# A change to a kernel

A Trainium2 kernel in raw Bass. Each change is traced through the code before it is run; then its result is given, and at the end why.

## The inputs

From the reference program:

~~~python
kernel_name = 'mk_gnn_resnorm_d4_gnn_r32_eda0b3'
~~~

The reference program's inputs, by name, type and shape:

~~~text
x: float32 [3125, 64]
src: int32 [100000]
dst: int32 [100000]
edge_attr_16: float32 [100000, 16]
edge_attr_64: float32 [100000, 64]
edge_attr_9: float32 [100000, 9]
edge_type_64: int32 [100000]
edge_weight1: float32 [100000, 1]
L0_gnn_W_l: float32 [64, 64]
L0_gnn_b_l: float32 [64]
L0_gnn_W_r: float32 [64, 64]
L0_gnn_b_r: float32 [64]
L0_gnn_W_e: float32 [16, 64]
L0_gnn_att: float32 [4, 16]
L0_gnn_bias: float32 [64]
L0_gnn_gamma: float32 [64]
L0_gnn_beta: float32 [64]
L1_gnn_Wq: float32 [64, 128]
L1_gnn_Cqk: float32 [64, 9, 128]
L1_gnn_Cv: float32 [64, 9, 128]
L1_gnn_k_w1: float32 [64, 64]
L1_gnn_k_b1: float32 [64]
L1_gnn_k_w2: float32 [64, 128]
L1_gnn_k_b2: float32 [128]
L1_gnn_v_w1: float32 [64, 64]
L1_gnn_v_b1: float32 [64]
L1_gnn_v_w2: float32 [64, 128]
L1_gnn_v_b2: float32 [128]
L1_gnn_W_out: float32 [128, 64]
L1_gnn_W_self: float32 [64, 64]
L1_gnn_gamma: float32 [64]
L1_gnn_beta: float32 [64]
L2_gnn_Wq: float32 [64, 64]
L2_gnn_bq: float32 [64]
L2_gnn_Wk: float32 [64, 64]
L2_gnn_bk: float32 [64]
L2_gnn_Wv: float32 [64, 64]
L2_gnn_bv: float32 [64]
L2_gnn_Wo: float32 [64, 64]
L2_gnn_bo: float32 [64]
L2_gnn_Wf: float32 [64, 64]
L2_gnn_bf: float32 [64]
L2_gnn_gamma: float32 [64]
L2_gnn_beta: float32 [64]
L3_gnn_basis: float32 [64, 64, 64]
L3_gnn_comp: float32 [64, 64]
L3_gnn_bias: float32 [64]
L3_gnn_res_w: float32 [64, 64]
L3_gnn_res_b: float32 [64]
L3_gnn_gamma: float32 [64]
L3_gnn_beta: float32 [64]
~~~

## The kernel

This version passes the check below. Parts that the changes do not touch are left out, as marked.

~~~python
import concourse.bass as bass
from concourse import mybir
from contextlib import ExitStack
F32 = mybir.dt.float32
I32 = mybir.dt.int32
BF16 = mybir.dt.bfloat16
F32R = mybir.dt.float32r
U16 = mybir.dt.uint16
ALU = mybir.AluOpType
ACT = mybir.ActivationFunctionType
AX = mybir.AxisListType
NODES, EDGES, D = 3125, 100000, 64
# ... lines 13 to 16 left out
C = 8
# ... lines 18 to 23 left out
HEADS = [4, 8, 4, 4]
SUMS = [68, 136, 68, 64]
ROW = [s + h for s, h in zip(SUMS, HEADS)]
# ... lines 27 to 71 left out
def graph_kernel(nc, x, dst_shifted, src, ea16t, ea64t, ea9t, etype, ew, src8, type8, w64, we8, cfix, w1, w2, b1, b2, wout, vecs, basis,
# ... lines 73 to 93 left out
    with top:
        def sb(name, shape, dt=F32, ctx=top):
            return ctx.enter_context(nc.sbuf_tensor(unique(name), shape, dt))
# ... lines 97 to 103 left out
        IDENT = sb("IDENT", [P, P])
# ... lines 105 to 174 left out
        with ExitStack() as ctx:
# ... lines 176 to 198 left out
            with nc.Block() as block:
# ... lines 200 to 231 left out
                def _(pool):
                    nc.gpsimd.memset(ONES[:, :], 1.0).then_inc(consts, 1)
                    nc.gpsimd.memset(IDENT[:, :], 0.0).then_inc(consts, 1)
                    nc.gpsimd.iota(TH[:, :], [[1, KT]], base=0, channel_multiplier=K).then_inc(consts, 1)
                    pool.wait_ge(consts, 3)
                    nc.gpsimd.affine_select(out=IDENT[:, :], in_=IDENT[:, :], compare_op=ALU.not_equal, fill=1.0,
# ... lines 238 to 251 left out
                def _(v):
# ... lines 253 to 257 left out
                    nc.vector.tensor_tensor(FD[:, :, :], IDENT[:, :].unsqueeze(2).to_broadcast([P, P, 2]),
# ... lines 259 to 310 left out
                def _(pe):
# ... lines 312 to 315 left out
                    nc.tensor.transpose(PR[0][0:64, 0:64], wcol("res_w"), IDENT[0:64, 0:64]).then_inc(tposed, 1)
                    nc.tensor.transpose(PR[1][0:64, 0:64], wcol("comp"), IDENT[0:64, 0:64]).then_inc(tposed, 1)
        def project(weights, n_out, biases, tables, keep, spread_at=None, spread_tab=spread, width=64, relations=None, pieces=None):
            per = 512 // n_out
            units = [(k, min(per, K - k)) for k in range(0, K, per)]
            with ExitStack() as ctx:
# ... lines 322 to 345 left out
                with nc.Block() as block:
                    @block.tensor
                    def _(pe):
                        for g, (k0, m) in enumerate(GROUPS):
                            if g >= 2:
                                pe.wait_ge(t_copied, g - 1)
                            for c in range(m):
                                last = nc.tensor.transpose(PT[g % 2][0:64, c * P:(c + 1) * P], X[:, k0 + c, :],
                                                           IDENT[:, :])
# ... lines 355 to 458 left out
        def project_relations(WHI, WLO, SRC_X, XG, xg_in):
            with ExitStack() as ctx:
# ... lines 461 to 477 left out
                with nc.Block() as block:
# ... lines 479 to 492 left out
                    def _(pe):
                        def turn(g):
# ... lines 495 to 502 left out
                            for c in range(m):
                                last = nc.tensor.transpose(
                                    PT[g % 2][:, c * P:(c + 1) * P],
                                    XX[:, k0 + c, :, :].rearrange("p a f -> p (a f)"), IDENT[:, :])
# ... lines 507 to 543 left out
                        for u in range(0, K * 8, 2):
                            k, g = u // 8, u % 8
                            act.wait_ge(m_done, u + 1)
                            if k >= 3 and g == 0:
                                act.wait_ge(stored[k % 3], 32 * (k // 3))
                            nc.scalar.activation(YS[k % 3][:, g * 512:(g + 1) * 512], PO[u % 6][:, :], ACT.Copy)\
                              .then_inc(act_copied, 1)
                            if g == 2 and k in TURN_AT:
                                high(TURN_AT[k])
                    @block.vector
                    def _(v):
                        def split(g):
                            k0, m = GROUPS[g]
                            v.wait_ge(t_high, g + 1)
                            lo = XT2[64:128, k0 * P:(k0 + m) * P]
                            nc.vector.tensor_tensor(lo, PT[g % 2][64:128, 0:m * P], lo.bitcast(F32),
                                                    ALU.subtract).then_inc(t_split, 1)
                        for a in range(2):
                            nc.vector.tensor_copy(XX[:, 0:4, a, :], X[:, 0:4, :]).then_inc(first_doubled, 1)
                        split(0)
                        split(1)
                        for u in range(1, K * 8, 2):
                            k, g = u // 8, u % 8
                            v.wait_ge(m_done, u + 1)
                            if k >= 3 and g == 1:
                                v.wait_ge(stored[k % 3], 32 * (k // 3))
                            nc.vector.tensor_copy(YS[k % 3][:, g * 512:(g + 1) * 512], PO[u % 6][:, :])\
                              .then_inc(dve_copied, 1)
                            if g == 5 and k in TURN_AT:
                                split(TURN_AT[k])
                        for r in range(4):
                            m = min(8 * r + 8, K) - 8 * r
                            v.wait_ge(res_done, r + 1)
                            nc.vector.tensor_tensor(
                                KEEP[:, 8 * r:8 * r + m, :], PT[r % 2][:, 0:m * 64].rearrange("p (k n) -> p k n", k=m),
                                vec("res_b").unsqueeze(1).to_broadcast([P, m, 64]), ALU.add).then_inc(res_copied, 1)
                        v.wait_ge(res_copied, 4)
                        nc.vector.tensor_scalar(KEEP[:, :, :], KEEP[:, :, :], 0.0, None, ALU.max)\
                          .then_inc(res_copied, 1)
                    @block.sync
                    def _(sp):
                        sp.dma_start(x3_tab.rearrange("(p k) f -> p k f", k=K), X[:, :, :]).then_inc(x_stored, 16)
                        sp.dma_start(SRC_X[:, :], src).then_inc(src_in, 16)
                        for k in range(K):
                            for half in range(2):
                                sp.wait_ge(act_copied, 4 * k + 2 * half + 2)
                                sp.wait_ge(dve_copied, 4 * k + 2 * half + 2)
                                part = slice(RELS * 32 * half, RELS * 32 * (half + 1))
                                sp.dma_start(rel_v[k, :, part], YS[k % 3][:, part]).then_inc(stored[k % 3], 16)
                        for b in range(3):
                            sp.wait_ge(stored[b], 32 * len(range(b, K, 3)))
        def row_view(tab, t):
            return tab.rearrange("(p j) f -> p j f", j=J)[:, bass.ds(t * C, C), :]
        def before(n, b):
            return n - (1 - b)
        class Edges:
            def __init__(self, ctx, layer, tables, indices, deep=2):
                self.layer, self.tables, self.indices, self.deep = layer, tables, indices, deep
                self.H, self.R = HEADS[layer], SUMS[layer]
                self.FE = self.H * CH
                self.weights = self.R > self.FE
                self.running_max = layer < 2
                self.ctx = ctx
                self.N_READY = (10, 8, 7, 7)[layer] + deep - 2
                H, R = self.H, self.R
                self.MS = [SC[b][:, R:R + H, :] for b in range(2)]
                self.IDX = {n: self.pair(f"IDX_{n}", [P, C], I32) for n in indices}
                self.G = [self.several(f"G{g}", [P, C, w]) for g, (_, w, _) in enumerate(tables)]
                if layer == 0:
                    turns = ctx.enter_context(nc.psum_tensor(unique("TURNS"), [P, 1024], F32))
                    rows_of = lambda n: turns[:, 0:n * (1 + C)].rearrange("p (r j) -> p r j", j=1 + C)
                    self.MSG, self.XI = rows_of(R), [rows_of(64)] * 2
                else:
                    self.MSG = (self.wide("MSG", R) if layer > 1 else sb("MSG", [P, R, 1 + C], F32, ctx))
                if layer == 1:
                    decays = ctx.enter_context(nc.psum_tensor(unique("DECAYS"), [P, 1024], F32))
                    self.DEC = [decays[:, 0:112 * (1 + C)].rearrange("p (r j) -> p r j", j=1 + C),
                                sb("DEC_REST", [P, R - 112, 1 + C], F32, ctx)]
                else:
                    self.DEC = self.pair("DEC", [P, R, 1 + C])
# ... lines 624 to 629 stand in the diff
                    self.EX = self.pair("EX", [P, 2, H, C])
                self.ARG = sb("ARG", [P, 2, H, C], F32, ctx)
                self.LG = sb("LG", [P, H, 1 + C], F32, ctx)
                self.BR = sb("BR", [P, H, 1 + C], F32, ctx)
                if layer != 1:
                    self.T1 = sb("T1", [P, C, self.FE], F32, ctx)
                self.idx_in = [self.sem(f"idx_in{b}") for b in range(2)]
                self.attr_in, self.stored = ([self.sem(f"{name}{d}") for d in range(deep)] for name in ("attr_in", "stored"))
                self.rows_in = [[self.sem(f"rows{g}_in{d}") for d in range(deep)] for g in range(len(tables))]
                self.ready, self.a_steps, self.b_steps = self.sem("ready"), self.sem("a_steps"), self.sem("b_steps")
                self.args_ready, self.exps_ready = self.sem("args_ready"), self.sem("exps_ready")
                self.decays_ready, self.scanned = self.sem("decays_ready"), self.sem("scanned")
                self.max_carried = self.sem("max_carried")
                if layer == 2:
                    self.sent = self.sem("sent")
                self.copied_out, self.weighted = self.sem("copied_out"), self.sem("weighted")
                if layer in (0, 2):
                    self.RAW = self.several("RAW", [P, C, 64])
                    if layer == 0:
                        self.XE = self.pair("XE", [P, 64, 1 + C])
                    else:
                        self.XI = self.pair("XI", [P, 64, 1 + C])
                        rows_and_factors = ctx.enter_context(nc.psum_tensor(unique("XE"), [P, 1024], F32))
                        self.XE = [rows_and_factors[:, 0:64 * (1 + C)].rearrange("p (f j) -> p f j", j=1 + C)] * 2
                        self.EX = [rows_and_factors[:, 640 + 64 * b:704 + 64 * b]
                                   .rearrange("p (a h j) -> p a h j", a=2, h=H) for b in range(2)]
                    self.HOLD = self.pair("HOLD", [P, 64, 1 + C]) if layer == 0 else self.DEC
                    self.FIRST = sb("FIRST", [P, 64], F32, ctx)
                    self.raw_in = [self.sem(f"raw_in{d}") for d in range(deep)]
                    self.raw_turned, self.held, self.expanded = (self.sem("raw_turned"), self.sem("held"),
                                                                 self.sem("expanded"))
                    self.x_steps, self.first_in = self.sem("x_steps"), self.sem("first_in")
            def sem(self, name):
                return phase_semaphore(name)
            def pair(self, name, shape, dt=F32):
                return [sb(f"{name}{b}", shape, dt, self.ctx) for b in range(2)]
            def several(self, name, shape, dt=F32):
                return [sb(f"{name}{d}", shape, dt, self.ctx) for d in range(self.deep)]
            def place(self, t, n, b):
                return (b, n) if self.deep == 2 else (t % self.deep, t // self.deep)
            def wide(self, name, rows):
                two_banks = self.ctx.enter_context(nc.psum_tensor(unique(name), [P, 1024], F32))
                return two_banks[:, 0:rows * (1 + C)].rearrange("p (r j) -> p r j", j=1 + C)
            def bank(self, name):
                return self.ctx.enter_context(nc.psum_tensor(unique(name), [P, 512], F32))
            def constants(self, eng):
                fills = [(SC[1][:, 0:self.R, :], 0.0), (self.MS[1], NEG), (self.BR[:, :, :], NEG)]
                if self.running_max:
                    fills += [(self.LG[:, :, 0:1], NEG)]
                fills += [(self.DEC[b][:, :, :], 0.0) for b in range(2)]
                if self.layer == 0:
                    fills += [(self.HOLD[b][:, :, :], 0.0) for b in range(2)]
                fills += [(self.OUT[d][:, :, self.R:], 0.0) for d in range(self.deep)]
                for ap, value in fills:
                    eng.memset(ap, value).then_inc(self.ready, 1)
                assert len(fills) == self.N_READY, len(fills)
            def first_rows(self, pool, table):
                pool.indirect_dma_start(out=self.FIRST[:, :], out_offset=None, in_=table,
                                        in_offset=bass.IndirectOffsetOnAxis(ap=FIRST_DST[:, 0:1], axis=0))\
                    .then_inc(self.first_in, 16)
            def load_spread(self, sp, t, n, b, first):
                d = self.place(t, n, b)[0]
                if not first:
                    wait(sp, self.raw_turned, t + 1 - self.deep)
                sp.dma_start(self.RAW[d][:, :, :], row_view(spread, t)).then_inc(self.raw_in[d], 16)
            def turn(self, act, t, n, b, first):
                d, m = self.place(t, n, b)
                wait(act, self.raw_in[d], (m + 1) * 16)
                if not first:
                    if self.layer == 0:
                        wait(act, self.expanded, t)
                        wait(act, self.scanned, t - 1)
                    else:
                        wait(act, self.expanded, t - 1)
                if self.layer == 0:
                    if first:
                        wait(act, self.first_in, 16)
                    carry = self.FIRST[:, :].unsqueeze(2) if first else self.XE[1 - b][:, :, C:C + 1]
                    nc.scalar.activation(self.XI[b][:, :, 0:1], carry, ACT.Copy)
                elif first:
# ... lines 710 to 763 left out
            def maxima(self, v, st, t, n, b, first):
                nc_v, H, MS = nc.vector, self.H, self.MS
# ... lines 766 to 770 left out
                st.then(nc_v.tensor_tensor_scan(flat(MS[b][:, 0:H, :]), flat(self.BR[:, :, :]),
# ... lines 772 to 774 left out
                st.do(nc_v.tensor_tensor(self.ARG[:, 0, :, :], MS[b][:, 0:H, 0:C], MS[b][:, 0:H, 1:1 + C],
                                         ALU.subtract))
                st.then(nc_v.tensor_tensor(self.ARG[:, 1, :, :], self.LG[:, :, 1:1 + C], MS[b][:, 0:H, 1:1 + C],
# ... lines 778 to 780 left out
            def sums(self, v, t, n, b, first, rows, weight=None):
                H, FE, R = self.H, self.FE, self.R
# ... lines 783 to 786 left out
                if weight is None:
                    w = self.EX[b][:, 1, :, :].unsqueeze(2).to_broadcast([P, H, CH, C])
# ... lines 789 to 815 left out
            def factors(self, act, t, n, b, first):
                H, FE, R = self.H, self.FE, self.R
# ... lines 818 to 825 left out
                if self.running_max:
# ... lines 827 to 832 left out
                    nc.scalar.activation(self.DEC[b][:, 0:FE, 1:1 + C].rearrange("p (h c) j -> p h c j", c=CH),
                                         decay.unsqueeze(2).to_broadcast([P, H, CH, C]), ACT.Copy)\
# ... lines 835 to 855 left out
            def store_rows(self, act, t, n, b, early):
                R, H = self.R, self.H
# ... lines 858 to 861 left out
                WD = R + H if self.running_max else R
# ... lines 863 to 873 left out
        def edges_0(src_ap):
            with ExitStack() as ctx:
# ... lines 876 to 878 left out
                WE8 = sb("WE8", [P, C, 64], F32, ctx)
# ... lines 880 to 887 left out
                HID = ctx.enter_context(nc.psum_tensor(unique("HID"), [P, 1024], F32))
# ... lines 889 to 897 left out
                with nc.Block() as block:
                    @block.sync
                    def _(sp):
                        def load_weights():
                            sp.dma_start(WE8[:, :, :].rearrange("p j f -> p (j f)"), we8).then_inc(we_in, 16)
                            for ap, source in ((B1[:, :], b1), (W1[:, :], w1), (W2[:, :], w2), (B2F[:, :], b2)):
                                sp.dma_start(ap, source).then_inc(w_in, 16)
                        def split_bias():
                            wait(sp, b2_steps, 4)
                            for i, row in enumerate((B2HI, B2LO)):
                                for a in range(2):
                                    sp.dma_start(B2R[i:i + 1, a, :].bitcast(F32), row[:, :].bitcast(F32))\
                                      .then_inc(b2_in, 16)
                        def store_weights(t):
                            wait(sp, wkv_out, t * 2 + 2)
                            sp.dma_start(row_view(wkv_tab, t), WKV[t % 4][:, :, :]).then_inc(wkv_stored[t % 4], 16)
                        sp.dma_start(SRC[:, :], src_ap).then_inc(src_in, 16)
                        def step(t, n, b, first, last):
                            d = t % 4
                            e.load_spread(sp, t, n, b, first)
                            wait(sp, projected, t - 3)
                            sp.dma_start(ATTR_T[d][:, :], ea16t[bass.ds(t, 1), :, :].rearrange("a c p -> c (a p)"))\
                              .then_inc(e.attr_in[d], 16)
                            wait(sp, hidden, t - 3)
                            sp.dma_start(EAT[d][:, :], ea64t[bass.ds(t, 1), :, :].rearrange("a p n -> p (a n)"))\
                              .then_inc(eat_in[d], 16)
                            if first:
                                load_weights()
                            if t == 1:
                                split_bias()
                                wait(sp, zq_ready, 1)
                                sp.dma_start(row_view(spread_q, 0), ZQ[:, :, :]).then_inc(spread_q_zeroed, 16)
                            if not first:
                                sp.dma_start(row_view(spread_q, t), ZQ[:, :, :]).then_inc(spread_q_zeroed, 16)
                            if t % 8 == 0 and 0 < t <= 40:
                                null_carries(sp, 0, t // 8 - 1)
                            if t >= 6:
                                store_weights(t - 6)
                                e.send_rows(sp, t - 6)
                        all_chunks(step)
                        for t in range(NCH - 6, NCH):
                            store_weights(t)
                            e.send_rows(sp, t)
                        for d in range(4):
                            wait(sp, wkv_stored[d], len(range(d, NCH, 4)) * 16)
                        e.drain_stores(sp)
                        wait(sp, spread_q_zeroed, NCH * 16)
                    @block.gpsimd
                    def _(pool):
                        e.first_rows(pool, xr_tab)
                        wait(pool, src_in, 16)
                        for t in range(NCH):
                            e.gather(pool, t, C, SRC, e.weighted)
                    @block.tensor
                    def _(pe):
                        def hide(t, n, b, first):
                            d, m = e.place(t, n, b)
                            wait(pe, eat_in[d], (m + 1) * 16)
                            if not first:
                                wait(pe, rectified, t)
                            for a in range(2):
                                last = nc.tensor.matmul(HID[:, 512 * a:512 * a + 512], W1[64 * a:64 * a + 64, :],
                                                        EAT[d][64 * a:64 * a + 64, :], start=True, stop=True)
                            last.then_inc(hidden, 1)
                        def weigh(t, b, half, early):
                            if not early:
                                wait(pe, wkv_out, t * 2 + half)
                            if half == 0:
                                wait(pe, rectified, t + 1)
                            for i in range(2):
                                cc = 2 * half + i
                                nc.tensor.matmul(WK[:, 512 * i:512 * i + 512], ONER[:, :],
                                                 B2R[:, :, :].rearrange("p a n -> p (a n)"), start=True, stop=False)
                                for a in range(2):
                                    last = nc.tensor.matmul(WK[:, 512 * i + 256 * a:512 * i + 256 * a + 256],
                                                            HT[b][:, a, cc * P:(cc + 1) * P], W2[:, :],
                                                            start=False, stop=(a == 1))
                            last.then_inc(wkv_done, 1)
                        def project_attributes(t, n, b, first):
                            d, m = e.place(t, n, b)
                            wait(pe, e.attr_in[d], (m + 1) * 16)
                            if not first:
                                wait(pe, proj_used, t)
# ... lines 981 to 986 stand in the diff
                                project_attributes(0, 0, 0, True)
                                wait(pe, w_in, 16 * 4)
                                hide(0, 0, 0, True)
                                wait(pe, b2_in, 16 * 4)
                            weigh(t, b, 0, first)
                            if not last:
# ... lines 993 to 998 stand in the diff
                        wait(act, e.ready, e.N_READY)
                        def breaks(t):
                            nc.scalar.activation(e.BR[:, :, 1:1 + C], BREAK[:, t * C:t * C + C].unsqueeze(1)
                                                 .to_broadcast([P, 4, C]), ACT.Copy).then_inc(broken, 1)
                        breaks(0)
                        def rectify(t, b):
                            wait(act, hidden, t + 1)
                            if t >= 2:
                                wait(act, wkv_done, t * 2 - 2)
                            nc.scalar.activation(HT[b][:, :, :].rearrange("p a n -> p (a n)"), HID[:, :], ACT.Relu,
                                                 bias=B1[:, 0:1]).then_inc(rectified, 1)
                        def take_weights(t, n, b, half):
                            d, m = e.place(t, n, b)
                            if half == 0:
                                wait(act, wkv_stored[d], m * 16)
                            wait(act, wkv_done, t * 2 + half + 1)
                            nc.scalar.activation(WKV[d][:, 4 * half:4 * half + 4, :].rearrange("p c n -> p (c n)"),
                                                 WK[:, :], ACT.Copy).then_inc(wkv_out, 1)
                        def step(t, n, b, first, last):
                            if first:
                                e.turn(act, 0, 0, 0, True)
                                wait(act, w_in, 16 * 4)
                                rectify(0, 0)
                            if not last:
                                e.turn(act, t + 1, n + b, 1 - b, False)
                            if not first:
                                take_weights(t - 1, before(n, b), 1 - b, 1)
                                e.store_rows(act, t - 1, before(n, b), 1 - b, t < 5)
                            e.factors(act, t, n, b, first)
                            if not last:
                                e.carry_maxima(act, t, b)
                                breaks(t + 1)
                            take_weights(t, n, b, 0)
                            if not last:
                                rectify(t + 1, 1 - b)
                        all_chunks(step)
                        take_weights(NCH - 1, NCH // 2 - 1, 1, 1)
                        e.store_rows(act, NCH - 1, NCH // 2 - 1, 1, False)
                    @block.vector
                    def _(v):
                        e.constants(nc.vector)
                        nc.vector.memset(ZQ[:, :, :], 0.0).then_inc(zq_ready, 1)
                        wait(v, e.ready, e.N_READY)
                        wait(v, w_in, 16 * 4)
                        nc.vector.tensor_copy(ONER[:, :], ONES[:, :]).then_inc(b2_steps, 1)
                        nc.vector.tensor_scalar(B2R[:, :, :], W2[:, :].unsqueeze(1).to_broadcast([P, 2, 256]), 0.0,
                                                None, ALU.mult).then_inc(b2_steps, 1)
                        nc.vector.tensor_copy(B2HI[:, :], B2F[:, :]).then_inc(b2_steps, 1)
                        wait(v, b2_steps, 3)
                        nc.vector.tensor_tensor(B2LO[:, :], B2F[:, :], B2HI[:, :].bitcast(F32), ALU.subtract)\
                          .then_inc(b2_steps, 1)
                        T = PROJ[:, :].rearrange("p (j f) -> p j f", j=C)
                        def add_own(t, b):
                            wait(v, projected, t + 1)
                            nc.vector.tensor_tensor(T, T, e.XE[b][:, :, 1:1 + C].rearrange("p f j -> p j f"), ALU.add)\
                              .then_inc(own_added, 1)
                        def logits(t, n, b, first):
                            LG = e.LG
                            st = Steps(v, e.a_steps, t * 6)
                            wait(v, own_added, t + 1)
                            d, m = e.place(t, n, b)
                            wait(v, e.rows_in[0][d], (m + 1) * (16 * C))
                            st.then(nc.vector.tensor_tensor(e.T1[:, :, :], T, e.G[0][d][:, :, :], ALU.add))
                            st.then(nc.vector.scalar_tensor_tensor(out=T, in0=e.T1[:, :, :], scalar=0.2,
                                                                   in1=e.T1[:, :, :], op0=ALU.mult, op1=ALU.max))
                            st.then(nc.vector.tensor_tensor(T, T, vec("att").unsqueeze(1).to_broadcast([P, C, 64]),
                                                            ALU.mult))
                            if not first:
                                wait(v, e.args_ready, t)
                            nc.vector.tensor_reduce(LG[:, :, 1:1 + C].rearrange("p h j -> p j h"),
                                                    T.rearrange("p j (h c) -> p j h c", c=CH), AX.X, ALU.add)\
                              .then_inc(proj_used, 1)
                            wait(v, proj_used, t + 1)
                            wait(v, broken, t + 1)
                            e.maxima(v, st, t, n, b, first)
                            assert st.n == 6, st.n
                        def step(t, n, b, first, last):
                            if first:
                                e.expand(v, 0, 0, 0, True)
                                add_own(0, 0)
# ... lines 1079 to 1085 left out
        def edges_2(src_ap, src8_ap, KV3, NODE_F):
            with ExitStack() as ctx:
# ... lines 1088 to 1098 left out
                with nc.Block() as block:
# ... lines 1100 to 1124 left out
                    def _(pe):
# ... lines 1126 to 1137 left out
                        def turn_back(i):
                            wait(pe, taken, i + 1)
                            wait(pe, placed, 5 * i)
                            for q in range(8):
                                ins = nc.tensor.transpose(BACK[:, q * P:(q + 1) * P], TURNED[:, q * P:(q + 1) * P],
                                                          IDENT[:, :])
# ... lines 1144 to 1153 left out
                    def _(act):
# ... lines 1155 to 1171 left out
                        def step(t, n, b, first, last):
                            if first:
                                e.turn(act, t, n, b, True)
                            e.factors(act, t, n, b, first)
# ... lines 1176 to 1225 left out
        def edges_3(WHI, WLO, XG, xg_in):
            with ExitStack() as ctx:
# ... lines 1228 to 1247 left out
                with nc.Block() as block:
# ... lines 1249 to 1271 left out
                    def _(pe):
                        def turn(i):
                            wait(pe, doubled, i + 1)
                            wait(pe, masked, MASKS * i)
                            for q in range(8):
                                ins = nc.tensor.transpose(XT8[:, q * P:(q + 1) * P],
                                                          X2[:, q, :, :].rearrange("p a f -> p (a f)"), IDENT[:, :])
# ... lines 1279 to 1305 left out
                    def _(act):
# ... lines 1307 to 1321 left out
                        def step(t, n, b, first, last):
                            e.factors(act, t, n, b, first)
# ... lines 1324 to 1331 left out
                    def _(v):
                        e.constants(nc.vector)
                        wait(v, numbered, 1)
                        for a in range(2):
# ... lines 1336 to 1338 left out
                            nc.vector.tensor_copy(TWO[rows, :], IDENT[rows, 64 * a:64 * a + 64]).then_inc(weights_made, 1)
# ... lines 1340 to 1394 left out
        def edges_1(src_ap):
            with ExitStack() as ctx:
# ... lines 1397 to 1423 left out
                with nc.Block() as block:
# ... lines 1425 to 1491 left out
                    def _(pe):
                        wait(pe, w_in, 32)
                        wait(pe, cf_lo, 1)
                        def turn(t, n, b, first):
# ... lines 1496 to 1498 left out
                            for c in range(C):
                                last = nc.tensor.transpose(
                                    XT[:, c * P:(c + 1) * P],
                                    e.G[0][b][:, c, :], IDENT[:, :])
# ... lines 1503 to 1529 left out
                    def _(act):
# ... lines 1531 to 1564 left out
                        def step(t, n, b, first, last):
                            if not first:
                                e.factors(act, t - 1, before(n, b), 1 - b, isinstance(t, int) and t == 1)
# ... lines 1568 to 1581 left out
                        e.factors(act, NCH - 1, NCH // 2 - 1, 1, False)
# ... lines 1583 to 1590 left out
                    def _(v):
                        nc.vector.tensor_reduce(ODD[:, 0:1], IDENT[:, :].rearrange("p (q a) -> p a q", a=2)[:, 1:2, :],
# ... lines 1593 to 1641 left out
                        def logits(t, n, b, first, beside):
                            flat = lambda ap: ap.rearrange("p h j -> p (h j)")
                            MS = e.MS[b]
# ... lines 1645 to 1721 left out
        def finish_layer(layer):
            H, R, WD = HEADS[layer], SUMS[layer], ROW[layer]
            FE = H * CH
            has_weights = R > FE
            groups = H // 4
            GR = 64 + 4 * has_weights
            AHEAD = 4
            with ExitStack() as ctx:
                def s(name):
                    return phase_semaphore(name)
                def bank(name):
                    return ctx.enter_context(nc.psum_tensor(unique(name), [P, 512], F32))
                GN = sb("GN", [P, K, WD], F32, ctx)
                GC = sb("GC", [P, K, WD], F32, ctx)
                MX = sb("MX", [P, K, H], F32, ctx)
# ... lines 1737 to 1774 left out
                with nc.Block() as block:
# ... lines 1776 to 1804 left out
                    def _(pe):
                        for g in range(groups):
                            pe.wait_ge(c_rows, g + 1)
                            for n in range(3):
                                last = nc.tensor.transpose(CP[g][0:GR, n * P:(n + 1) * P], LROW[g][:, n, :], IDENT[:, :])
                            last.then_inc(c_tp, 1)
                        for g in range(groups):
                            pe.wait_ge(c_sum, g + 1)
                            for n in range(2):
                                nc.tensor.transpose(CB[g][:, n * P:n * P + GR], CS[g][0:GR, n, 0:P], IDENT[0:GR, 0:GR])\
# ... lines 1815 to 1823 left out
                        for g, (k0, m) in enumerate(MERGES):
                            if project_agg:
# ... lines 1826 to 1829 left out
                                for c in range(m):
                                    last = nc.tensor.transpose(TP[g % 2][0:FE, c * P:c * P + NP],
                                                               GN[N, k0 + c, 0:FE], IDENT[N, N])
# ... lines 1833 to 1902 left out
                    def _(v):
# ... lines 1904 to 1963 left out
                        def merge(g):
# ... lines 1965 to 1973 left out
                            if has_weights:
# ... lines 1975 to 1978 left out
                                st.then(tt(MX[N, ks, :], MX[N, ks, :], has.to_broadcast([NP, m, H]), ALU.mult))
                            if layer < 2:
# ... lines 1981 to 1983 left out
                                for G in (GN, GC):
                                    st.do(tt(by_head(G), by_head(G),
                                             G[N, ks, R:WD].unsqueeze(3).to_broadcast([NP, m, H, CH]), ALU.mult))
# ... lines 1987 to 1992 left out
                            if layer == 2:
                                tt(by_head(GN), by_head(GN), MX[N, ks, :].unsqueeze(3).to_broadcast([NP, m, H, CH]),
# ... lines 1995 to 2182 left out
~~~

## The check

Each version is built for the chip and then run in the instruction-level simulator with its race detector on. The run must end, and the outputs must be finite and agree with the reference within bounds. A version can fail by a data race, a semaphore race, a deadlock, NaN or inf, wrong values, a read of memory that it has not written, or a refusal by the build. The simulator fills memory that was never written with NaN and refuses most reads of bytes that still belong to an earlier tile. The race detector takes semaphore waits and drains, with what follows from them, as order. Queue order serves between TensorE's matmuls and transposes, except in the row-tile case below; on another engine it does not order a compute instruction's write after an earlier compute instruction's read, whatever the distance. It also counts as data races, when nothing orders them, two engines on one PSUM bank and 32-partition quadrant, reads included; two matmuls from different row tiles of one tiling mode into one bank and quadrant; and two Pool instructions in which different Q7 cores both read or both write the same 16 partitions, the cores being counted from each operand's start partition. A wait on an engine's compute instruction covers its earlier compute instructions. Most reads of SBUF or PSUM bytes last written under another tensor's name are refused, padding included.

## Change 1, to the kernel above

~~~diff
--- before.py
+++ after.py
@@ -624,6 +624,7 @@
                 self.OUT = self.several("OUT", [P, C, R + H])
                 if layer == 0:
                     factors = self.bank("FACTORS")
+                    self.SPARE = factors[:, 4 * H * C:512]
                     self.EX = [factors[:, 2 * H * C * b:2 * H * C * (b + 1)]
                                .rearrange("p (a h j) -> p a h j", a=2, h=H) for b in range(2)]
                 elif layer != 2:
@@ -981,6 +982,10 @@
                             nc.tensor.matmul(PROJ[:, :], ATTR_T[d][:, :],
                                              WE8[:, :, :].rearrange("p j f -> p (j f)"), start=True, stop=True)\
                               .then_inc(projected, 1)
+                        def idle_products():
+                            for _ in range(4):
+                                nc.tensor.matmul(e.SPARE, IDENT[:, :], WE8[:, 0:6, :].rearrange("p j f -> p (j f)"),
+                                                 start=True, stop=True)
                         def step(t, n, b, first, last):
                             if first:
                                 wait(pe, we_in, 16)
@@ -993,6 +998,7 @@
                                 project_attributes(t + 1, n + b, 1 - b, False)
                                 hide(t + 1, n + b, 1 - b, False)
                             weigh(t, b, 1, False)
+                            idle_products()
                         all_chunks(step)
                     @block.scalar
                     def _(act):
~~~

### Trace

1. Hunk 1 (layer 0 only): `self.SPARE = factors[:, 4 * H * C:512]`, a view of the PSUM bank FACTORS. Hunk 2 defines `idle_products()`: four matmuls, IDENT stationary, `WE8[:, 0:6, :]` moving, output `e.SPARE`, each `start=True, stop=True`, with no wait and no increment. Hunk 3 calls it at the end of every PE step in `edges_0`, after `weigh(t, b, 1, False)`.

2. Shapes. Layer 0 has H = HEADS[0] = 4 and C = 8, so 4·H·C = 128 and SPARE is columns 128 to 511, 384 fp32. The moving operand is 6·64 = 384 columns. IDENT is [P, P] F32 and WE8 is [P, C, 64] F32, so the contraction is over all partitions and the output is [P, 384]. Both operands are fp32 and the output lies within one bank, 1536 bytes at offset 512. The shapes agree.

3. Is WE8 fully written? `sp.dma_start(WE8[:, :, :].rearrange("p j f -> p (j f)"), we8)` writes all of it, and PE holds `wait(pe, we_in, 16)` in its first step. The existing `project_attributes` matmul uses WE8 as its moving operand with `ATTR_T[d][:, :]` as stationary. Does that make WE8 hold 128 partitions? The allocation `sb("WE8", [P, C, 64], ...)` says so, so the partition counts match IDENT. IDENT was built in an earlier block by Pool and is used by PE in earlier transposes. The operands close.

4. Who else touches the bank? EX[b] is `factors[:, 2 * H * C * b:2 * H * C * (b + 1)]`: EX[0] in columns 0 to 63, EX[1] in 64 to 127. SPARE is disjoint in bytes, but the same 2 KiB bank, in all four quadrants. EX is written by ScalarE in `e.factors(act, ...)` (its body is mostly left out) and read in `sums` by VectorE: `w = self.EX[b][:, 1, :, :].unsqueeze(2).to_broadcast([P, H, CH, C])`. The decay source in `factors` feeds an activation too, whose defining line is left out. The Trainium skill's PSUM page states that two different engines on one bank and quadrant collide even at disjoint columns, and the check counts that as a data race.

5. Question: do existing waits order PE's idle products against ScalarE's `factors` and VectorE's `sums`? On the PE side, in step t, before the products come the waits of `weigh(t, b, 1, False)`: `wait(pe, wkv_out, t * 2 + 1)`, which is satisfied by `take_weights(t, n, b, 0)` on ScalarE. That follows `e.factors(act, t, n, b, first)` in ScalarE's queue. A wait on an engine's compute instruction covers its earlier compute instructions, so ScalarE's factors(t) precede the products of step t. For t = 0: wkv_out ≥ 1, incremented after factors(0).

6. In the other direction: factors(t+1) on ScalarE must come after the products of step t. ScalarE's step t+1 begins with `take_weights(t, ..., 1)`, which waits `wkv_done` ≥ 2t+2, incremented by the last matmul of `weigh(t, b, 1)`. The products are issued after that matmul, and carry no increment. So ScalarE passes that wait while the four products may still be running, then does store_rows and factors(t+1). Between them, ScalarE has no wait on a later PE instruction that a printed line shows; rectify(t+1) waits `hidden` at t+2, whose `hide(t+1)` stands before the products. `projected` for t+2 would come only in PE step t+1. The factors(t+1) writes to EX therefore are unordered with the products of step t.

7. Could factors(t+1) wait transitively through VectorE on something after the products? It needs maxima(t+1), hence `own_added` t+2 and `projected` t+2. `project_attributes(t+1)` is issued in PE step t, before the products. So that chain stops short of them as well.

8. VectorE reads EX[b] in `sums` for chunk t, after ScalarE's factors(t). The PE wait of step 5 covers ScalarE's work, and nothing printed makes PE step t wait for VectorE's sums(t). `proj_used` at t+1, awaited by `project_attributes(t+1)`, comes from logits(t), which precedes sums(t), since sums needs the factors of those logits. So sums(t) reading FACTORS may run alongside the products: a second conflict on the same bank, on every step from t = 0.

9. Other places: SPARE is read by nobody, so its values cannot change outputs. Does `start=True` harm EX? It clears has_written bits, not data, so EX keeps its values. PE queue order serves between the products themselves. No semaphore count changes, so no new deadlock or semaphore race appears.

10. Ranking: the unordered PE write against the VectorE read of EX in `sums(t)` is met first, at t = 0, with the ScalarE write of factors(1) following. Both are bank conflicts in all quadrants of FACTORS. The forecast is a data race reported by the detector.

Verdict before the run: it fails with a data race (chance of passing: 4 in 100).

### Result

The version failed with a data race.

~~~text
PsumBankConflict: PSUM bank conflict (core 0): PE WRITE(FACTORS) and the earlier DVE READ(FACTORS) both use PSUM bank 2, partitions 0-31, and nothing orders them: the earlier instruction is DVE instruction #79 and engine PE is only synchronized with DVE instructions through #76.
Prior Instruction I-9136 : DVE TensorCopy out=[dt.float32@TURNS_set+577:[[1024, 128], [9, 4], [1, 8]]] in=[dt.float32@FACTORS_set+32:[[512, 128], [1, 32]]]  update:S[b_steps]++1
Current Instruction I-4126 :  PE Matmult out=[dt.float32@FACTORS_set+128:[[512, 128], [1, 384]]] in=[dt.float32@WE8_set:[[512, 128], [1, 384]], dt.float32@IDENT_set:[[128, 128], [1, 128]]] start_tensor_calc=True stop_tensor_calc=True tile_size=(128, 128) tile_position=(0, 0) 
~~~

## Trying a fix

Step 8 found this fault. DVE instruction #79, the TensorCopy that reads FACTORS+32 (the EX[0] weights) and increments b_steps, meets the PE Matmult writing FACTORS+128 (SPARE). PE is synchronized with DVE only through #76. A repair must supply an output bank already handed back to PE; step 6's conflict needs the same.

~~~diff
--- before.py
+++ after.py
@@ -625,5 +625,4 @@
                 if layer == 0:
                     factors = self.bank("FACTORS")
-                    self.SPARE = factors[:, 4 * H * C:512]
                     self.EX = [factors[:, 2 * H * C * b:2 * H * C * (b + 1)]
                                .rearrange("p (a h j) -> p a h j", a=2, h=H) for b in range(2)]
@@ -966,4 +965,6 @@
                             if half == 0:
                                 wait(pe, rectified, t + 1)
+                            else:
+                                idle_products()
                             for i in range(2):
                                 cc = 2 * half + i
@@ -985,5 +986,5 @@
                         def idle_products():
                             for _ in range(4):
-                                nc.tensor.matmul(e.SPARE, IDENT[:, :], WE8[:, 0:6, :].rearrange("p j f -> p (j f)"),
+                                nc.tensor.matmul(WK[:, 0:384], IDENT[:, :], WE8[:, 0:6, :].rearrange("p j f -> p (j f)"),
                                                  start=True, stop=True)
                         def step(t, n, b, first, last):
@@ -999,5 +1000,4 @@
                                 hide(t + 1, n + b, 1 - b, False)
                             weigh(t, b, 1, False)
-                            idle_products()
                         all_chunks(step)
                     @block.scalar
~~~

In the second half of `weigh`, `wkv_out` at 2t+1 shows that ScalarE has read WK. The products write there next, and the bias matmul with `start=True` overwrites all 512 columns in queue order. The following `wkv_done` covers the products before `take_weights` reads. No count, wait or PSUM space is added. WK's allocation is left out; a dtype or bank start other than its uses suggest is the small remaining risk. Chance of passing: 93 in 100.

The patched version passed the check.

The run confirms that the products in WK leave no conflict that the check finds; the patched version was not run on a chip. The patch cures the fault. The cause's "A repair must supply an output bank already handed back to PE" is false: waits ordering both engines' uses of FACTORS would also serve. The products no longer end the step, and the second `wkv_done` now follows them. WK's allocation was a guess at left-out lines.

## Why change 1 failed

The rule that decides the case is on the Trainium skill's PSUM page: two engines may not use one bank and quadrant at once, even at disjoint columns. By that page a chip is harmed where the two accesses overlap in time: it raises PSUM_COLLISION and the colliding read returns mostly wrong data.

Before the change no printed PE instruction wrote FACTORS, so its uses by ScalarE and VectorE needed no order against PE.

The trace in hindsight. The forecast was right. Step 8 decided it, though the copy itself stands in left-out lines and step 4 quoted the broadcast `w` instead.

Step 6 is false in "ScalarE's step t+1 begins with `take_weights(t, ..., 1)`": unless it is the last step, `e.turn(act, t + 1, ...)`, there for chunk t+2, comes first. Its printed waits name no PE instruction.

The conflict of steps 6 and 7 with ScalarE's next `factors` rests partly on left-out lines of `factors` and of VectorE's step, and no run showed it alone. The patched version puts no product in FACTORS, so it lacks that conflict too. The first result settles that VectorE's read is unordered with the products.

To carry over. When matmuls are added into unused columns of a PSUM bank, list every other engine that reads or writes any column of that bank in the quadrants the matmuls write. Find an order both ways for each of them, readers included: the matmuls after its earlier accesses, and its later accesses after the matmuls.
